# A change to a kernel

A Trainium2 kernel in raw Bass. Each change is traced through the code before it is run; then its result is given, and at the end why.

## The inputs

From the reference program:

~~~python
kernel_name = 'mk_gnn_preln_d2_gnn_r32_f0a046'
~~~

The reference program's inputs, by name, type and shape:

~~~text
x: float32 [3125, 128]
src: int32 [53125]
dst: int32 [53125]
L0_gnn_enc_w1: float32 [128, 128]
L0_gnn_enc_b1: float32 [128]
L0_gnn_enc_w2: float32 [128, 128]
L0_gnn_enc_b2: float32 [128]
L0_gnn_conv_w: float32 [5, 128, 128]
L0_gnn_gru_wih: float32 [384, 128]
L0_gnn_gru_whh: float32 [384, 128]
L0_gnn_gru_bih: float32 [384]
L0_gnn_gru_bhh: float32 [384]
L0_gnn_dec_w1: float32 [128, 128]
L0_gnn_dec_b1: float32 [128]
L0_gnn_dec_w2: float32 [128, 128]
L0_gnn_dec_b2: float32 [128]
L1_gnn_W1: float32 [256, 128]
L1_gnn_b1: float32 [256]
L1_gnn_W2: float32 [128, 256]
L1_gnn_b2: float32 [128]
~~~

## The kernel

This version passes the check below. Parts that the changes do not touch are left out, as marked.

~~~python
import concourse.bass as bass
from concourse import mybir
from contextlib import ExitStack
def gnn_kernel(nc, x, src, dst, enc_w1T, enc_b1, enc_w2T, enc_b2, conv_wT, gru_wihT, gru_whhT,
               gru_bih, gru_bhh, dec_w1T, dec_b1, dec_w2T, dec_b2, l1_w1T, l1_b1, l1_w2T, l1_b2, out):
    F32, F16, BF16, I32 = mybir.dt.float32, mybir.dt.float16, mybir.dt.bfloat16, mybir.dt.int32
    FP8 = mybir.dt.float8e3
    ALU, ACT, AX = mybir.AluOpType, mybir.ActivationFunctionType, mybir.AxisListType
    N, F = x.shape
    E = src.shape[0]
    L = conv_wT.shape[0]
    G = 3 * F
    HID = l1_w1T.shape[1]
    P = 125
    T = N // P
    assert T * P == N
    W = 4
    KW = 7
    PW = 112
    assert KW * PW * W >= N
    DP = (N + W - 1) // W * W
    NW = DP // W
    RL = 17
    NR = E // RL
    assert NR * RL == E
    SL = 128
    TR = (E - SL) // RL + 2
    NS = NR // P
    assert NS * P == NR
    J = 14
    GW = [5, 5, 4]
    NBT = KW * PW // J
    BL = 4
    BANKS = 3
    assert sum(GW) == J and PW % J == 0 and NBT % BL == 0 and BL * len(GW) % BANKS == 0
    TOP = 4096.0
    assert TOP > KW * PW * W
    LIMIT = 1000.0
    MAGIC = 12582912.0
    TC = 4
    CH = [(t, min(TC, T - t)) for t in range(0, T, TC)]
    NC = len(CH)
    NORMS = [(0, 4), (4, NC)]
# ... lines 44 to 46 left out
    table = nc.dram_tensor("edge_table", (TR, 2 * SL), I32, kind="Internal").ap()
    comb_dram = nc.dram_tensor("comb_scratch", (L, F, G), F32, kind="Internal").ap()
    ctx = ExitStack()
    with ctx:
        def sb(name, shape, dt):
            return ctx.enter_context(nc.sbuf_tensor(name, shape, dt))
        def sem(name):
            return ctx.enter_context(nc.semaphore(name))
        def carve(region, at, shape, dt):
            size = {F32: 4, I32: 4, F16: 2, BF16: 2}[dt]
            n = size
            for s in shape[1:]:
                n *= s
            v = region[0:shape[0], at:at + n].bitcast(dt)
            if len(shape) == 3:
                v = v.rearrange("p (a b) -> p a b", a=shape[1])
            if len(shape) == 4:
                v = v.rearrange("p (a b c) -> p a b c", a=shape[1], b=shape[2])
            return v
        AT = sb("AT", [128, T * DP], FP8)
        CT = sb("CT", [128, T * N + 3], FP8)
        HT = sb("HT", [128, N], F32)
        H16 = sb("H16", [128, 2, T, 2, F], F16)
        AT3 = AT[:, :].rearrange("p (t d) -> p t d", t=T)
# ... lines 71 to 97 left out
        PS = [ctx.enter_context(nc.psum_tensor(f"PS{i}", [128, 512], F32)) for i in range(8)]
        o = [0]
        def early(shape, dt):
            size = {F32: 4, I32: 4, F16: 2, BF16: 2}[dt]
            n = size
            for s in shape[1:]:
                n *= s
            v = carve(CT, o[0], shape, dt)
            o[0] += (n + 31) // 32 * 32
            return v
# ... lines 108 to 132 left out
        combS = early([128, L, G], F32)
        assert o[0] <= T * N, o[0]
        p2 = [0]
        def late(shape, dt):
            size = {F32: 4, I32: 4, F16: 2, BF16: 2}[dt]
            n = size
            for d in shape[1:]:
                n *= d
            v = carve(AT, p2[0], shape, dt)
            p2[0] += (n + 31) // 32 * 32
            return v
        w1 = late([128, HID], F32)
        w2 = late([128, HID // F, F], F32)
        l1b2 = late([128, F], F32)
        onesL = late([128, 128], F32)
        dinvB = late([128, N], F32)
        U32 = late([P, T, F], F32)
        OUT = late([P, T, F], F32)
        V16 = H16[:, 0, :, :, :]
        Z16 = late([P, T, 2 * F], F16).rearrange("p t (h f) -> p t h f", h=2)
        assert p2[0] <= T * DP
        gp = [0, 0]
        def spare(r, shape, dt):
            n = 2 if dt == F16 else 4
            for d in shape[1:]:
                n *= d
            v = carve((AT, CT)[r], gp[r], shape, dt)
            gp[r] += (n + 31) // 32 * 32
            return v
        gH, gA, gB, gD, gH1, gH2 = [spare(0, [128, N], F32) for _ in range(6)]
        gX, gU = [spare(1, [P, T, F], F32) for _ in range(2)]
        EC = E // T
        ebuf = spare(1, [1, 2, EC], I32)
        genc1, genc2 = [spare(1, [128, F], F32) for _ in range(2)]
        gcw = spare(1, [128, G], F32)
        gw1 = spare(1, [128, HID], F32)
        gw2 = spare(1, [128, HID // F, F], F32)
        gb2 = spare(1, [128, 1], F32)
        assert gp[0] <= T * DP and gp[1] <= T * N
        AGG, RB, ZB, NB, IB, TB, CB = (0, 1), 2, 3, 4, 5, 6, 7
        NBLK = T * T
        NCG = (NBLK + 3) // 4
        AHEAD = 4
        ENC = 4 * (NC + 1)
        COMB = [ENC + 2 * l for l in range(L)]
        PART = {4 * g + 10: (0, g) for g in range(NC - 1)}
        PART.update({ENC + n: cg for n, cg in enumerate(
            [(1, 0), (1, 1), (0, NC - 1)] + [(1, g) for g in range(2, NC)]
            + [(c, g) for c in range(2, AHEAD) for g in range(NC)])})
        assert max(PART) < NBT and len(PART) == AHEAD * NC
        EA, EC1, EC2, EB = 1, 6, 7, 0
        WBANK = (RB, ZB, NB)
        agg_bank = lambda q: PS[(IB, TB, CB)[q] if q < AHEAD - 1 else AGG[q % 2]]
        CPS = 8
        SPOT = [11, 14, 16, 19, 21, 24]
        CHOST = [q for q in range(AHEAD, L * NC) if 0 < q % NC < NC - 1]
        cgroups = lambda q: ([m for m in range(CPS * CHOST.index(q), CPS * CHOST.index(q) + CPS) if m < NCG]
                             if q in CHOST else [])
        table_loaded = sem("table_loaded"); samples_loaded = sem("samples_loaded")
        row_len_set = sem("row_len_set"); window_starts = sem("window_starts")
        compares_ready = sem("compares_ready"); samples_counted = sem("samples_counted")
        rows_found = sem("rows_found")
        rows_gathered = [sem(f"rows_gathered{k}") for k in range(KW)]
        keys_ready = sem("keys_ready"); keys_transposed = sem("keys_transposed")
        keys_copied = sem("keys_copied"); onehot_iotas = sem("onehot_iotas")
        onehots_ready = sem("onehots_ready"); windows_counted = sem("windows_counted")
        window_bank_free = sem("window_bank_free")
        ident_set = sem("ident_set"); ident16_set = sem("ident16_set"); gate_biases = sem("gate_biases")
        mhalf_set = sem("mhalf_set"); weights_loaded = sem("weights_loaded")
        weights2_loaded = sem("weights2_loaded"); x_loaded = sem("x_loaded"); x_reloaded = sem("x_reloaded")
        late_ones_set = sem("late_ones_set")
        variances_ready = sem("variances_ready"); roots_ready = sem("roots_ready")
        tile_normalized = sem("tile_normalized"); scales2_ready = sem("scales2_ready")
        x_transposed = sem("x_transposed"); x_copied = sem("x_copied"); enc1_product = sem("enc1_product")
        enc1_relu = sem("enc1_relu"); enc2_product = sem("enc2_product"); state_encoded = sem("state_encoded")
        encoded_transposed = sem("encoded_transposed"); encoded_copied = sem("encoded_copied")
        encoded_hi = sem("encoded_hi"); encoded_lo = sem("encoded_lo")
        comb_product = sem("comb_product"); comb_copied = sem("comb_copied"); comb_stored = sem("comb_stored")
        comb_loaded = [sem("comb_loaded0"), sem("comb_loaded1")]
        sum_ready = sem("sum_ready"); sum_copied = sem("sum_copied"); hidden_product = sem("hidden_product")
        reset_product = sem("reset_product"); update_product = sem("update_product")
        input_product = sem("input_product"); reset_gate = sem("reset_gate"); update_gate = sem("update_gate")
        new_gate = sem("new_gate"); reset_hidden = sem("reset_hidden"); new_input = sem("new_input")
        state_ready = sem("state_ready"); state_transposed = sem("state_transposed"); state_hi = sem("state_hi")
        state_lo = sem("state_lo")
        blocks_ready = sem("blocks_ready"); degree_summed = sem("degree_summed")
        blocks_copied = [sem("blocks_copied_vector"), sem("blocks_copied_scalar")]
# ... lines 220 to 251 left out
        def evac_block_group(eng, m):
            b0, nb = 4 * m, min(4, NBLK - 4 * m)
            eng.wait_ge(blocks_ready, m + 1)
            if 4 * m + nb > T * (T - 1):
                eng.wait_ge(degree_summed, T)
            if m < 2:
                eng.wait_ge(comb_stored, 16)
            o_, i_ = CT[0:P, b0 * P:(b0 + nb) * P], PS[CB][0:P, 0:nb * P]
            if m % 2 == 0:
                nc.vector.tensor_copy(o_, i_, saturate=False).then_inc(blocks_copied[0], 1)
            else:
                nc.scalar.activation(o_, i_, ACT.Copy, saturate=False).then_inc(blocks_copied[1], 1)
        def general_vector(dve):
            n = [0]
            def link(ins):
                n[0] += 1
                ins.then_inc(general_chain, 1)
                dve.wait_ge(general_chain, n[0])
            def norm(k):
                for t in range(T):
                    link(nc.vector.bn_stats(stat[0:P, 0, :], gX[:, t, :]))
                    link(nc.vector.bn_aggr(mv[0:P, t, :], stat[0:P, 0, :]))
                nc.vector.tensor_scalar(mv[0:P, :, 1], mv[0:P, :, 1], 1e-5, None, ALU.add).then_inc(gvariances_ready, 1)
                dve.wait_ge(groots_ready, k + 1)
                nc.vector.scalar_tensor_tensor(lnb[0:P, :], mv[0:P, :, 0], -1.0, lnsc[0:P, :], ALU.mult, ALU.mult
                                               ).then_inc(gnorm_ready, 1)
# ... lines 278 to 297 left out
            with dve.Fori(0, L) as l:
# ... lines 299 to 303 left out
                for c, (t0, nt) in enumerate(CH):
                    w = nt * P
                    H = gH[:, t0 * P:t0 * P + w]
# ... lines 307 to 309 left out
                    dve.wait_ge(gnew_input, l * (2 * NC) + (2 * c + 1))
                    nc.vector.tensor_tensor(rS[:, 0:w], PS[IB][:, 0:w], rS[:, 0:w], ALU.add).then_inc(gnew_input, 1)
                    dve.wait_ge(gnew_gate, l * (3 * NC) + (3 * c + 1))
                    nc.vector.tensor_tensor(H, H, nS[:, 0:w], ALU.subtract).then_inc(gnew_gate, 1)
# ... lines 314 to 317 left out
            dve.wait_ge(gstate_ready, L * NC)
            nc.vector.tensor_scalar(gH, gH, 0.0, None, ALU.max).then_inc(gstate_relu, 1)
            for c, (t0, nt) in enumerate(CH):
                y = yS[0:P, 0:nt * F].rearrange("p (t f) -> p t f", t=nt)
# ... lines 322 to 345 left out
            link(nc.vector.tensor_tensor(gA, gA, gD, ALU.mult))
            nc.vector.tensor_scalar(gA, gA, gb2[:, 0:1], None, ALU.add).then_inc(gsum2_ready, 1)
            for c, (t0, nt) in enumerate(CH):
                dve.wait_ge(gsum2_transposed, c + 1)
# ... lines 350 to 352 left out
        def general_tensor(pe):
            def to_features(k):
                for c, (t0, nt) in enumerate(CH):
                    pe.wait_ge(gtile_normalized, k * T + t0 + nt)
                    if k * NC + c >= 1:
                        pe.wait_ge(gnormal_copied, k * NC + c)
                    for j in range(nt):
                        last = nc.tensor.transpose(PS[TB][:, j * P:(j + 1) * P], gU[:, t0 + j, :], ident[0:P, 0:P])
                    last.then_inc(gnormal_transposed, 1)
# ... lines 362 to 370 left out
            with pe.Fori(0, L) as l:
                pe.wait_ge(glayer_weights, l * 16 + 16)
                pe.wait_ge(gsum_ready, l * 2 + 2)
                for c, (t0, nt) in enumerate(CH):
                    w = nt * P
                    H, A = gH[:, t0 * P:t0 * P + w], gA[:, t0 * P:t0 * P + w]
# ... lines 377 to 381 left out
                    nc.tensor.matmul(PS[NB][:, 0:w], whh[:, 2 * F:G], H, start=True, stop=True)
                    nc.tensor.matmul(PS[IB][:, 0:w], gcw[:, 2 * F:G], A, start=True, stop=True).then_inc(ggate_products, 1)
            pe.wait_ge(gstate_relu, 1)
            for c, (t0, nt) in enumerate(CH):
# ... lines 386 to 417 left out
        def general_scalar(act):
            def normalized(k):
                act.wait_ge(gnorm_ready, k + 1)
                if k:
                    act.wait_ge(gnormal_transposed, NC)
                for t in range(T):
                    nc.scalar.activation(gU[:, t, :], gX[:, t, :], ACT.Relu, bias=lnb[0:P, t:t + 1],
                                         scale=lnsc[0:P, t:t + 1]).then_inc(gtile_normalized, 1)
                for c, (t0, nt) in enumerate(CH):
                    act.wait_ge(gnormal_transposed, k * NC + c + 1)
                    nc.scalar.activation(gB[:, t0 * P:(t0 + nt) * P], PS[TB][:, 0:nt * P], ACT.Copy).then_inc(gnormal_copied, 1)
            normalized(0)
            for c, (t0, nt) in enumerate(CH):
# ... lines 431 to 461 left out
        def _(sp):
# ... lines 463 to 469 left out
            for d, v in ((enc1, enc_w1T), (enc2, enc_w2T), (convT, conv_wT.rearrange("l k m -> k l m")),
# ... lines 471 to 474 left out
                sp.dma_start(d, v).then_inc(weights_loaded, 16)
            sp.wait_ge(comb_copied, L)
            sp.dma_start(comb_dram.rearrange("l k m -> k l m"), combS).then_inc(comb_stored, 16)
            sp.wait_ge(comb_stored, 16)
            for l in range(L):
                if l >= 2:
                    sp.wait_ge(input_product, (l - 1) * NC)
                sp.dma_start(comb[:, l % 2, :], comb_dram[l, :, :]).then_inc(comb_loaded[l % 2], 16)
            sp.wait_ge(sum_ready, (L - 1) * NC)
            sp.dma_start(X32[0:P], x.rearrange("(t p) f -> p t f", p=P)).then_inc(x_reloaded, 16)
            sp.wait_ge(sum_ready, L * NC)
            sp.dma_start(w1, l1_w1T).then_inc(weights2_loaded, 16)
            sp.dma_start(w2, l1_w2T).then_inc(weights2_loaded, 16)
# ... lines 488 to 499 left out
                def edge_loads(first):
                    with sp.Fori(0, T) as k:
                        sp.wait_ge(gedges_used, first + k + 1)
                        sp.dma_start(ebuf[:, 0, :], src.rearrange("(k e) -> k e", e=EC)[bass.ds(k, 1), :]
                                     ).then_inc(gedges_loaded, 16)
                        sp.dma_start(ebuf[:, 1, :], dst.rearrange("(k e) -> k e", e=EC)[bass.ds(k, 1), :]
                                     ).then_inc(gedges_loaded, 16)
# ... lines 507 to 520 left out
        def _(pool):
# ... lines 522 to 552 left out
            for c, (t0, nt) in enumerate(CH):
# ... lines 554 to 557 left out
                pool.tensor_tensor(H16[0:P, 0, t0:t0 + nt, 1, :],
                                   yS[0:P, 0:nt * F].rearrange("p (t f) -> p t f", t=nt),
                                   H16[0:P, 0, t0:t0 + nt, 0, :], ALU.subtract).then_inc(encoded_lo, 1)
            pool.wait_ge(variances_ready, len(NORMS) + 1)
            pool.tensor_tensor(dinv[0:P, :], deg[0:P, :], mhalf[0:P, :], ALU.pow).then_inc(roots_ready, 1)
            def low_half(c):
                t0, nt = CH[c]
                pool.wait_ge(input2_hi, c + 1)
                pool.tensor_tensor(V16[0:P, t0:t0 + nt, 1, :], U32[:, t0:t0 + nt, :], V16[0:P, t0:t0 + nt, 0, :],
                                   ALU.subtract).then_inc(input2_lo, 1)
            for c, (t0, nt) in enumerate(CH):
                pool.wait_ge(variances_ready, len(NORMS) + 2 + c)
                pool.tensor_tensor(lnsc[0:P, t0:t0 + nt], mv[0:P, t0:t0 + nt, 1], mhalf[0:P, 0:nt], ALU.pow
                                   ).then_inc(roots_ready, 1)
                if c == NC - 5:
                    pool.wait_ge(sum_ready, L * NC)
                    pool.memset(onesL, 1.0).then_inc(late_ones_set, 1)
                    low_half(0)
# ... lines 576 to 586 left out
        def _(dve):
            n = [0]
            def link(ins):
                n[0] += 1
                ins.then_inc(vector_chain, 1)
                dve.wait_ge(vector_chain, n[0])
# ... lines 593 to 602 left out
            link(nc.vector.scalar_tensor_tensor(cnt, PS[1][0:PW, 0:KW], -1.0, cnt, ALU.add, ALU.add))
            nc.vector.tensor_scalar(idx, cnt, 0.0, float(TR - 1), ALU.max, ALU.min).then_inc(rows_found, 1)
            def norm_stats(t0, t1):
                for t in range(t0, t1):
                    last = nc.vector.bn_stats(stat[0:P, t - t0, :], X32[0:P, t, :])
                link(last)
                for t in range(t0, t1):
                    last = nc.vector.bn_aggr(mv[0:P, t, :], stat[0:P, t - t0, :])
                link(last)
            def first_norm(c0, c1):
                for t0, nt in CH[c0:c1]:
                    norm_stats(t0, t0 + nt)
                t0, t1 = CH[c0][0], CH[c1 - 1][0] + CH[c1 - 1][1]
                nc.vector.tensor_scalar(mv[0:P, t0:t1, 1], mv[0:P, t0:t1, 1], 1e-5, None, ALU.add).then_inc(variances_ready, 1)
            dve.wait_ge(x_loaded, 16)
            first_norm(*NORMS[0])
# ... lines 619 to 641 left out
            with dve.Fori(0, NBT // BL) as i:
                for k in range(BL):
                    dve.wait_ge(windows_counted, i * (BL * len(GW)) + (k + 1) * len(GW))
                    for oh, io, v, n_ in ((ohP, iotaP, pT, P), (ohK, iotaK, kT, W * T)):
                        last = nc.vector.tensor_tensor(
# ... lines 647 to 649 left out
            def decoder_bias(c):
                t0, nt = CH[c]
                dve.wait_ge(dec2_product, c + 1)
                y = yS[0:P, 0:nt * F].rearrange("p (t f) -> p t f", t=nt)
                nc.vector.tensor_tensor(y, PS[CB][0:P, 0:nt * F].rearrange("p (t f) -> p t f", t=nt),
                                        dec2b[0:P, :].unsqueeze(1).to_broadcast([P, nt, F]),
                                        ALU.add).then_inc(dec2_biased, 1)
            def decoded(c):
                t0, nt = CH[c]
                if c == 0:
                    dve.wait_ge(x_reloaded, 16)
                y = yS[0:P, 0:nt * F].rearrange("p (t f) -> p t f", t=nt)
                dve.wait_ge(sigmoid_ready, c + 1)
                link(nc.vector.tensor_tensor(X32[0:P, t0:t0 + nt, :], X32[0:P, t0:t0 + nt, :], y, ALU.add))
                norm_stats(t0, t0 + nt)
                nc.vector.tensor_scalar(mv[0:P, t0:t0 + nt, 1], mv[0:P, t0:t0 + nt, 1], 1e-5, None, ALU.add
                                        ).then_inc(variances_ready, 1)
            def norm_scales(c):
                t0, nt = CH[c]
                dve.wait_ge(roots_ready, len(NORMS) + 1 + c + 1)
                sc = lnsc[0:P, t0:t0 + nt]
                link(nc.vector.scalar_tensor_tensor(sc, dinv[0:P, t0:t0 + nt], S1, sc, ALU.mult, ALU.mult))
                nc.vector.scalar_tensor_tensor(lnb[0:P, t0:t0 + nt], mv[0:P, t0:t0 + nt, 0], -1.0, sc,
                                               ALU.mult, ALU.mult).then_inc(scales2_ready, 1)
            def degrees():
                dve.wait_ge(degree_summed, T)
                link(nc.vector.tensor_reduce(chk[0:P, 0:1], deg[0:P, :], AX.X, ALU.add))
                nc.vector.tensor_scalar(deg[0:P, :], deg[0:P, :], 1.0, 1.0, ALU.add, ALU.max).then_inc(variances_ready, 1)
                dve.wait_ge(roots_ready, len(NORMS) + 1)
                link(nc.vector.tensor_scalar(dinvs[0:P, :], dinv[0:P, :], S0, None, ALU.mult))
            def high_half(c):
                t0, nt = CH[c]
                dve.wait_ge(input2_ready, t0 + nt)
                nc.vector.tensor_copy(V16[0:P, t0:t0 + nt, 0, :], U32[:, t0:t0 + nt, :]).then_inc(input2_hi, 1)
            def decoded_tail():
# ... lines 685 to 694 left out
                for c in range(NC + 2):
                    if c < NC:
# ... lines 697 to 701 left out
                        nc.vector.scalar_tensor_tensor(aggS[:, 0:w], PS[AGG[(c + 1) % 2]][:, 0:w], 1.0 / S1,
                                                       dinvB[:, n0:n0 + w], ALU.mult, ALU.mult).then_inc(sum1_scaled, 1)
                    if c >= 2:
                        t0, nt = CH[c - 2]
# ... lines 706 to 711 left out
                link(nc.vector.tensor_reduce(chk[0:P, 2:3], Z16[:, :, 0, :], AX.XY, ALU.max, apply_absolute_value=True))
                nc.vector.tensor_scalar(chk[0:P, 2:3], chk[0:P, 2:3], LIMIT * S0, None, ALU.is_gt).then_inc(check_ready, 1)
                dve.wait_ge(check_summed, 1)
                nc.vector.tensor_scalar(flag_f[:, 0:1], PS[RB][0:1, 0:1], float(E), None, ALU.not_equal)
# ... lines 716 to 730 left out
            link(nc.vector.memset(chk[:, :], 0.0))
            dve.wait_ge(encoded_lo, NC)
            link(nc.vector.tensor_reduce(chk[:, 1:2], HT[:, :], AX.X, ALU.max, apply_absolute_value=True))
            link(nc.vector.tensor_scalar(chk[:, 1:2], chk[:, 1:2], LIMIT, None, ALU.is_gt))
            for l in range(L):
                for c in range(NC + 2):
# ... lines 737 to 741 left out
                    if 1 <= c <= NC:
                        n0, w = CH[c - 1][0] * P, CH[c - 1][1] * P
                        H = HT[:, n0:n0 + w]
# ... lines 745 to 751 left out
                        dve.wait_ge(input_product, q)
                        nc.vector.tensor_tensor(rS[:, 0:w], PS[IB][:, 0:w], rS[:, 0:w], ALU.add).then_inc(new_input, 1)
                    if c >= 2 and l < L - 1:
                        t0, nt = CH[c - 2]
                        dve.wait_ge(state_hi, q - 1)
                        nc.vector.scalar_tensor_tensor(
                            H16[0:P, (l + 1) % 2, t0:t0 + nt, 1, :],
                            PS[TB][0:P, 0:nt * F].rearrange("p (t f) -> p t f", t=nt), S0,
                            H16[0:P, (l + 1) % 2, t0:t0 + nt, 0, :], ALU.mult, ALU.subtract).then_inc(state_lo, 1)
                    if 1 <= c <= NC:
                        dve.wait_ge(new_gate, q)
# ... lines 763 to 785 left out
        def _(pe):
# ... lines 787 to 801 left out
            def windows(b):
                pe.wait_ge(onehots_ready, b + 1)
                j = 0
                for g, gw in enumerate(GW):
                    n = b * len(GW) + g
                    pe.wait_ge(window_bank_free, n + 1)
                    for w in range(gw):
                        last = nc.tensor.matmul(PS[WBANK[n % BANKS]][0:P, w * W * T:(w + 1) * W * T],
                                                ohP[:, b % BL, :, j], ohK[:, b % BL, :, j], start=True, stop=True)
                        j += 1
                    last.then_inc(windows_counted, 1)
            def combine(l):
                pe.wait_ge(encoded_copied, NC)
                if l >= 1:
                    pe.wait_ge(comb_copied, l)
                nc.tensor.matmul(PS[EB][:, 0:G], convT[:, l, :], wih, start=True, stop=True).then_inc(comb_product, 1)
            def encoder(s, part):
                if part == 0 and s < NC:
                    t0, nt = CH[s]
                    pe.wait_ge(tile_normalized, t0 + nt)
                    if s >= 1:
                        pe.wait_ge(x_copied, s)
                    for j in range(nt):
                        last = nc.tensor.transpose(PS[EA][:, j * P:(j + 1) * P], X32[0:P, t0 + j, :], ident[0:P, 0:P])
                    last.then_inc(x_transposed, 1)
                if part == 1 and s >= 1:
                    w = CH[s - 1][1] * P
                    pe.wait_ge(enc1_relu, s)
                    if s >= 2:
                        pe.wait_ge(state_encoded, s - 1)
                    nc.tensor.matmul(PS[EC2][:, 0:w], enc2, rS[:, 0:w], start=True, stop=True).then_inc(enc2_product, 1)
                if part == 2 and s < NC:
                    w = CH[s][1] * P
                    pe.wait_ge(x_copied, s + 1)
                    if s == 0:
                        pe.wait_ge(weights_loaded, 14 * 16)
                    else:
                        pe.wait_ge(enc1_relu, s)
                    nc.tensor.matmul(PS[EC1][:, 0:w], enc1, aggS[:, 0:w], start=True, stop=True).then_inc(enc1_product, 1)
                if part == 3 and s >= 1:
                    t0, nt = CH[s - 1]
                    pe.wait_ge(state_encoded, s)
                    if s >= 2:
                        pe.wait_ge(encoded_copied, s - 1)
                    for j in range(nt):
                        last = nc.tensor.transpose(PS[EB][0:P, j * F:(j + 1) * F],
                                                   HT[:, (t0 + j) * P:(t0 + j + 1) * P], ident[:, :])
                    last.then_inc(encoded_transposed, 1)
            def aggregate(bank, w, n0, adj, halves, c, groups=(), loops=False, ready=None, between=None):
                m = list(groups)
                for t in range(T):
                    if between is not None and t % TC == 0:
                        between(t // TC)
                    if ready is not None and t % TC == 0:
                        pe.wait_ge(*ready(t // TC))
                    for h in range(2):
                        last = nc.tensor.matmul(bank[:, 0:w], halves[0:P, t, h, :], adj[0:P, t, n0:n0 + w],
                                                start=(t == 0 and h == 0), stop=(t == T - 1 and h == 1 and not loops))
                    if m and t in SPOT:
                        block_group(m.pop(0))
                if loops:
                    t0, nt = CH[c]
                    for j in range(nt):
                        for h in range(2):
                            last = nc.tensor.matmul(bank[:, j * P:(j + 1) * P], halves[0:P, t0 + j, h, :],
                                                    ident16[0:P, 0:P], start=False, stop=(j == nt - 1 and h == 1))
                return last
            def block_group(m):
                if m == 0:
                    pe.wait_ge(sum_copied, AHEAD - 1)
                else:
                    pe.wait_ge(blocks_copied[(m - 1) % 2], (m - 1) // 2 + 1)
                b0, nb = 4 * m, min(4, NBLK - 4 * m)
                for j in range(nb):
                    tr, tc = divmod(b0 + j, T)
                    last = nc.tensor.matmul(PS[CB][0:P, j * P:(j + 1) * P], AT3[0:P, tc, tr * P:(tr + 1) * P],
                                            ident16[0:P, 0:P], start=True, stop=True)
                last.then_inc(blocks_ready, 1)
            def gates(l, q, c, groups=()):
                n0, w = CH[c][0] * P, CH[c][1] * P
                H = HT[:, n0:n0 + w]
                cl = comb[:, l % 2, :]
                pe.wait_ge(reset_gate, q) if q else pe.wait_ge(window_bank_free, NBT * len(GW) + 1)
                nc.tensor.matmul(PS[RB][:, 0:w], whh[:, 0:F], H, start=True, stop=False)
                for m in groups[0:1]:
                    block_group(m)
                pe.wait_ge(update_gate, q) if q else pe.wait_ge(window_bank_free, NBT * len(GW) + 2)
                nc.tensor.matmul(PS[ZB][:, 0:w], whh[:, F:2 * F], H, start=True, stop=False)
                pe.wait_ge(reset_hidden, q) if q else pe.wait_ge(window_bank_free, NBT * len(GW) + 3)
                nc.tensor.matmul(PS[NB][:, 0:w], whh[:, 2 * F:G], H, start=True, stop=True).then_inc(hidden_product, 1)
                for m in groups[1:2]:
                    block_group(m)
                pe.wait_ge(sum_copied, q + 1)
                if c == 0:
                    pe.wait_ge(comb_loaded[l % 2], 16 * (l // 2 + 1))
                nc.tensor.matmul(PS[RB][:, 0:w], cl[:, 0:F], aggS[:, 0:w], start=False, stop=True).then_inc(reset_product, 1)
                nc.tensor.matmul(PS[ZB][:, 0:w], cl[:, F:2 * F], aggS[:, 0:w], start=False, stop=True).then_inc(update_product, 1)
                for m in groups[2:]:
                    block_group(m)
                pe.wait_ge(new_input, q) if q else None
                nc.tensor.matmul(PS[IB][:, 0:w], cl[:, 2 * F:G], aggS[:, 0:w], start=True, stop=True).then_inc(input_product, 1)
            def decode1(c):
                n0, w = CH[c][0] * P, CH[c][1] * P
                pe.wait_ge(state_ready, (L - 1) * NC + c + 1)
                if c == 0:
                    pe.wait_ge(state_lo, (L - 1) * NC)
                else:
                    pe.wait_ge(dec1_relu, c)
                nc.tensor.matmul(PS[TB][:, 0:w], dec1[:, :], HT[:, n0:n0 + w], start=True, stop=True).then_inc(dec1_product, 1)
            def decode2(c):
                t0, nt = CH[c]
                pe.wait_ge(dec1_relu, c + 1)
                if c == 0:
                    pe.wait_ge(blocks_copied[0], (NCG + 1) // 2)
                    pe.wait_ge(blocks_copied[1], NCG // 2)
                else:
                    pe.wait_ge(dec2_biased, c)
                for j in range(nt):
                    last = nc.tensor.matmul(PS[CB][0:P, j * F:(j + 1) * F], HT[:, (t0 + j) * P:(t0 + j + 1) * P],
                                            dec2[:, :], start=True, stop=True)
                last.then_inc(dec2_product, 1)
            def state_back(l, c):
                t0, nt = CH[c]
                q = l * NC + c
                pe.wait_ge(state_ready, q + 1)
                if q >= 1:
                    pe.wait_ge(state_lo, q)
                for j in range(nt):
                    last = nc.tensor.transpose(PS[TB][0:P, j * F:(j + 1) * F],
                                               HT[:, (t0 + j) * P:(t0 + j + 1) * P], ident[:, :])
                last.then_inc(state_transposed, 1)
            def last_chunks(l):
                def step(g):
                    if g == 2:
                        gates(l, (l + 1) * NC - 1, NC - 1)
                    if g == NC - 3:
                        state_back(l, NC - 2)
                    if g == NC - 2:
                        state_back(l, NC - 1)
                return step
            def aggregate_part(q, g):
                pe.wait_ge(encoded_lo, g + 1)
                t0, nt = CH[g]
                n0, w = CH[q][0] * P, CH[q][1] * P
                for t in range(t0, t0 + nt):
                    for h in range(2):
                        last = nc.tensor.matmul(agg_bank(q)[:, 0:w], H16[0:P, 0, t, h, :], AT3[0:P, t, n0:n0 + w],
                                                start=(t == 0 and h == 0), stop=(t == T - 1 and h == 1))
                if g == NC - 1:
                    last.then_inc(sum_ready, 1)
            for b in range(NBT):
                windows(b)
                if b < ENC:
                    encoder(*divmod(b, 4))
                if b in COMB:
                    combine(COMB.index(b))
                if b in PART:
                    aggregate_part(*PART[b])
            pe.wait_ge(ident16_set, 1)
            for l in range(L):
                for c in range(NC):
                    q = l * NC + c
                    if AHEAD <= q:
                        n0, w = CH[c][0] * P, CH[c][1] * P
                        if q >= 2:
                            pe.wait_ge(sum_copied, q - 1)
                        ready = between = None
                        if c == 0 and l >= 1:
                            ready = lambda g: (state_lo, (l - 1) * NC + g + 1)
                            between = last_chunks(l - 1)
                        aggregate(agg_bank(q), w, n0, AT3, H16[:, l % 2], c, cgroups(q)[0:len(SPOT)], ready=ready,
                                  between=between).then_inc(sum_ready, 1)
                    if 1 <= c <= NC:
                        gates(l, q - 1, c - 1, cgroups(q)[len(SPOT):])
                    if 2 <= c and l < L - 1:
                        state_back(l, c - 2)
                    if l == L - 1:
                        if 2 <= c:
                            decode1(c - 2)
                        if 3 <= c:
                            decode2(c - 3)
            def last_decodes(g):
                if g == 1:
                    gates(L - 1, L * NC - 1, NC - 1)
                if g == 2:
                    decode1(NC - 2)
                    decode2(NC - 3)
                if g == 3:
                    decode1(NC - 1)
                    decode2(NC - 2)
                if g == 4:
                    decode2(NC - 1)
                if g >= 2:
                    for c in range(2 * g - 4, min(2 * g - 2, NC)):
                        column_scales(c)
            def column_scales(c):
                t0, nt = CH[c]
                if c == 0:
                    pe.wait_ge(roots_ready, len(NORMS) + 1)
                    pe.wait_ge(update_gate, L * NC)
                if c >= 2:
                    pe.wait_ge(scales_copied, c - 1)
                for j in range(nt):
                    last = nc.tensor.matmul(PS[RB + c % 2][:, j * P:(j + 1) * P],
                                            dinv[0:P, t0 + j:t0 + j + 1].to_broadcast([P, 128]),
                                            ident[0:P, 0:P], start=True, stop=True)
                last.then_inc(scales_product, 1)
            def expand(c):
                w = CH[c][1] * P
                pe.wait_ge(sum1_scaled, c + 1)
                if c == 0:
                    pe.wait_ge(weights2_loaded, 48)
                    pe.wait_ge(scales_copied, NC)
                else:
                    pe.wait_ge(expand_relu, 2 * c)
                for k in range(HID // F):
                    nc.tensor.matmul(PS[RB + k][:, 0:w], w1[:, k * F:(k + 1) * F], aggS[:, 0:w],
                                     start=True, stop=True).then_inc(expand_product, 1)
            def project(c):
                nt = CH[c][1]
                pe.wait_ge(expand_relu, 2 * (c + 1))
                if c >= 1:
                    pe.wait_ge(projected_lo, c)
                for j in range(nt):
                    for k in range(HID // F):
                        last = nc.tensor.matmul(PS[IB][0:P, j * F:(j + 1) * F],
                                                (rS, zS)[k][:, j * P:(j + 1) * P], w2[:, k, :],
                                                start=(k == 0), stop=(k == 1))
                last.then_inc(project_product, 1)
            def last_projections(g):
                if g == 1:
                    expand(NC - 1)
                if g == 2:
                    project(NC - 2)
                if g == 4:
                    project(NC - 1)
            pe.wait_ge(sum_copied, L * NC - 1)
            for c in range(NC):
                n0, w = CH[c][0] * P, CH[c][1] * P
                if c >= 2:
                    pe.wait_ge(sum1_scaled, c - 1)
                if c == 1:
                    pe.wait_ge(sum_copied, L * NC)
                aggregate(PS[AGG[(c + 1) % 2]], w, n0, CT3, V16, c, loops=True,
                          ready=(lambda g: (input2_lo, g + 1)) if c == 0 else None,
                          between=last_decodes if c == 0 else None).then_inc(sum1_ready, 1)
                if c >= 1:
                    expand(c - 1)
                if c >= 2:
                    project(c - 2)
            for c in range(NC + 1):
# ... lines 1053 to 1057 left out
                if c < NC:
# ... lines 1059 to 1063 left out
                    aggregate(PS[AGG[c % 2]], w, n0, CT3, Z16, c, loops=True,
                              ready=(lambda g: (projected_lo, g + 1)) if c == 0 else None,
                              between=last_projections if c == 0 else None).then_inc(sum2_ready, 1)
                if c >= 1:
                    nt = CH[c - 1][1]
# ... lines 1069 to 1079 left out
        def _(act):
            def decode_sig(c):
                nt = CH[c][1]
                act.wait_ge(dec2_biased, c + 1)
                nc.scalar.activation(yS[0:P, 0:nt * F], yS[0:P, 0:nt * F], ACT.Sigmoid).then_inc(sigmoid_ready, 1)
            ndeg = [0]
            def degree(t):
                if ndeg[0] == 0:
                    act.wait_ge(comb_stored, 16)
                    act.wait_ge(window_bank_free, BANKS + NBT * len(GW))
                else:
                    act.wait_ge(degree_summed, ndeg[0])
                ndeg[0] += 1
                nc.scalar.activation(CT3[0:P, T - 1, :], AT3[0:P, t, 0:N], ACT.Copy, saturate=False,
                                     accum_out=deg[0:P, t:t + 1]).then_inc(degree_summed, 1)
            def column_scales(c):
                t0, nt = CH[c]
                act.wait_ge(scales_product, c + 1)
                if c == 0:
                    act.wait_ge(sum_ready, L * NC)
                nc.scalar.activation(dinvB[:, t0 * P:(t0 + nt) * P], PS[RB + c % 2][:, 0:nt * P], ACT.Copy
                                     ).then_inc(scales_copied, 1)
            def second_input(c):
                t0, nt = CH[c]
                if c == 0:
                    act.wait_ge(sum_ready, L * NC)
                act.wait_ge(scales2_ready, c + 1)
                for t in range(t0, t0 + nt):
                    nc.scalar.activation(U32[:, t, :], X32[0:P, t, :], ACT.Relu, bias=lnb[0:P, t:t + 1],
                                         scale=lnsc[0:P, t:t + 1]).then_inc(input2_ready, 1)
            def windows(b):
                for g in range(len(GW)):
                    n = b * len(GW) + g
                    w0 = b * J + sum(GW[:g])
                    gw = min(GW[g], NW - w0)
                    act.wait_ge(windows_counted, BL * len(GW) + n + 1)
                    nc.scalar.activation(
                        AT3[0:P, :, w0 * W:(w0 + gw) * W].rearrange("p t (w d) -> p w t d", w=gw),
                        PS[WBANK[n % BANKS]][0:P, 0:gw * W * T].rearrange("p (w t d) -> p w t d", w=gw, t=T),
                        ACT.Copy, saturate=False).then_inc(window_bank_free, 1)
            def encoder(s, part):
                if part == 0 and s < NC:
                    w = CH[s][1] * P
                    act.wait_ge(x_transposed, s + 1)
                    if s >= 1:
                        act.wait_ge(enc1_product, s)
                    nc.scalar.activation(aggS[:, 0:w], PS[EA][:, 0:w], ACT.Relu).then_inc(x_copied, 1)
                if part == 1 and s >= 1:
                    n0, w = CH[s - 1][0] * P, CH[s - 1][1] * P
                    act.wait_ge(enc2_product, s)
                    nc.scalar.activation(HT[:, n0:n0 + w], PS[EC2][:, 0:w], ACT.Identity, bias=bias[:, B_E2:B_E2 + 1]
                                         ).then_inc(state_encoded, 1)
                if part == 2 and s < NC:
                    w = CH[s][1] * P
                    act.wait_ge(enc1_product, s + 1)
                    if s == 0:
                        act.wait_ge(weights_loaded, 14 * 16)
                    else:
                        act.wait_ge(enc2_product, s)
                    nc.scalar.activation(rS[:, 0:w], PS[EC1][:, 0:w], ACT.Relu, bias=bias[:, B_E1:B_E1 + 1]
                                         ).then_inc(enc1_relu, 1)
                if part == 3 and s >= 1:
                    t0, nt = CH[s - 1]
                    act.wait_ge(encoded_transposed, s)
                    if s >= 2:
                        act.wait_ge(encoded_lo, s - 1)
                    nc.scalar.activation(yS[0:P, 0:nt * F], PS[EB][0:P, 0:nt * F], ACT.Copy, scale=S0).then_inc(encoded_copied, 1)
            act.wait_ge(keys_copied, 1)
            act.sem_inc(window_bank_free, BANKS)
            def aggregated(q):
                w = CH[q % NC][1] * P
                act.wait_ge(sum_ready, q + 1)
                if q >= 1:
                    act.wait_ge(input_product, q)
                nc.scalar.activation(aggS[:, 0:w], agg_bank(q)[:, 0:w], ACT.Copy, scale=1.0 / S0).then_inc(sum_copied, 1)
            for b in range(NBT):
                windows(b)
                if b < ENC:
                    encoder(*divmod(b, 4))
                if b in COMB:
                    act.wait_ge(comb_product, COMB.index(b) + 1)
                    nc.scalar.activation(combS[:, COMB.index(b), :], PS[EB][:, 0:G], ACT.Copy).then_inc(comb_copied, 1)
                if b == ENC + 4:
                    aggregated(0)
            act.wait_ge(gate_biases, 1)
            for l in range(L):
                for c in range(NC + 2):
                    q = l * NC + c
                    if c < NC:
                        for m in cgroups(q):
                            if m % 2 == 1:
                                evac_block_group(act, m)
                        if 0 <= q - 3 < T:
                            degree(q - 3)
                        if q >= 1:
                            aggregated(q)
                    if 1 <= c <= NC:
                        w = CH[c - 1][1] * P
                        act.wait_ge(reset_product, q)
                        if q >= 2:
                            act.wait_ge(new_gate, q - 1)
                        nc.scalar.activation(rS[:, 0:w], PS[RB][:, 0:w], ACT.Sigmoid, bias=bias[:, B_R:B_R + 1]
                                             ).then_inc(reset_gate, 1)
                        act.wait_ge(update_product, q)
                        if q >= 2:
                            act.wait_ge(state_ready, q - 1)
                        nc.scalar.activation(zS[:, 0:w], PS[ZB][:, 0:w], ACT.Sigmoid, bias=bias[:, B_Z:B_Z + 1]
                                             ).then_inc(update_gate, 1)
                    if l == L - 1 and NC - 1 <= c <= NC:
                        second_input(2 * (c - NC + 1))
                    if c >= 2 and l < L - 1:
                        t0, nt = CH[c - 2]
                        act.wait_ge(state_transposed, q - 1)
                        nc.scalar.activation(H16[0:P, (l + 1) % 2, t0:t0 + nt, 0, :],
                                             PS[TB][0:P, 0:nt * F].rearrange("p (t f) -> p t f", t=nt),
                                             ACT.Copy, scale=S0).then_inc(state_hi, 1)
                    if 1 <= c <= NC:
                        act.wait_ge(new_input, q)
                        nc.scalar.activation(nS[:, 0:w], rS[:, 0:w], ACT.Tanh, bias=bias[:, B_IN:B_IN + 1]
                                             ).then_inc(new_gate, 1)
                    if l == L - 1 and c == NC - 1:
                        second_input(1)
                    if l == L - 1 and c >= 2:
                        n0, w = CH[c - 2][0] * P, CH[c - 2][1] * P
                        act.wait_ge(dec1_product, c - 1)
                        nc.scalar.activation(HT[:, n0:n0 + w], PS[TB][:, 0:w], ACT.Relu, bias=bias[:, B_D1:B_D1 + 1]
                                             ).then_inc(dec1_relu, 1)
                    if l == L - 1 and c >= 3:
                        decode_sig(c - 3)
                    if l == L - 1 and c >= NC:
                        second_input(3 + c - NC)
                        for k in range(2 * (c - NC), 2 * (c - NC) + 2):
# ... lines 1212 to 1218 left out
            for c in range(1, NC + 2):
                if c <= NC:
                    w = CH[c - 1][1] * P
                    for k in range(HID // F):
# ... lines 1223 to 1225 left out
                        nc.scalar.activation((rS, zS)[k][:, 0:w], PS[RB + k][:, 0:w], ACT.Relu,
                                             bias=bias[:, B_L1 + k:B_L1 + k + 1]).then_inc(expand_relu, 1)
                if c >= 1 and c <= NC:
                    t0, nt = CH[c - 1]
                    act.wait_ge(project_product, c)
                    for j in range(nt):
                        last = nc.scalar.activation(Z16[:, t0 + j, 0, :], PS[IB][0:P, j * F:j * F + F], ACT.Copy,
                                                    scale=dinvs[0:P, t0 + j:t0 + j + 1])
                    last.then_inc(projected_hi, 1)
            for c in range(NC):
                w = CH[c][1] * P
                act.wait_ge(sum2_ready, c + 1)
                if c >= 1:
                    act.wait_ge(sum2_transposed, c)
                nc.scalar.activation(aggS[:, 0:w], PS[AGG[c % 2]][:, 0:w], ACT.Copy, scale=1.0 / S0
                                     ).then_inc(sum2_copied, 1)
            act.wait_ge(flag_ready, 1)
            with act.If(act.value_load(flag[0:1, 0:1], min_val=0, max_val=1000) > 0):
                general_scalar(act)
_IN = ['x', 'src', 'dst', 'enc_w1T', 'enc_b1', 'enc_w2T', 'enc_b2', 'conv_wT', 'gru_wihT', 'gru_whhT',
       'gru_bih', 'gru_bhh', 'dec_w1T', 'dec_b1', 'dec_w2T', 'dec_b2', 'l1_w1T', 'l1_b1', 'l1_w2T', 'l1_b2']
def layout(inputs):
# ... lines 1248 to 1252 left out
    H = g('gru_whh').shape[1]
# ... lines 1254 to 1265 left out
def kernel(**inputs):
    import numpy as np
    import concourse.bacc as bacc
    from concourse.bass_utils import run_bass_kernel_spmd
    nc = bacc.Bacc("TRN2", target_bir_lowering=False, num_devices=1)
    arrays = layout(inputs)
    args = [nc.dram_tensor(f"in_{n}", arrays[n].shape, mybir.dt.from_np(arrays[n].dtype),
                           kind="ExternalInput").ap() for n in _IN]
    out = nc.dram_tensor("out", inputs['x'].shape, mybir.dt.float32, kind="ExternalOutput").ap()
    gnn_kernel(nc, *args, out)
    r = run_bass_kernel_spmd(nc, [{f"in_{n}": arrays[n] for n in _IN}], core_ids=[0])
    return np.asarray(r.results[0]["out"])
~~~

## The check

Each version is built for the chip and then run in the instruction-level simulator with its race detector on. The run must end, and the outputs must be finite and agree with the reference within bounds. A version can fail by a data race, a semaphore race, a deadlock, NaN or inf, wrong values, a read of memory that it has not written, or a refusal by the build. The simulator fills memory that was never written with NaN and refuses most reads of bytes that still belong to an earlier tile.

## Change 1, to the kernel above

~~~diff
--- before.py
+++ after.py
@@ -172,20 +172,14 @@
         AGG, RB, ZB, NB, IB, TB, CB = (0, 1), 2, 3, 4, 5, 6, 7
         NBLK = T * T
         NCG = (NBLK + 3) // 4
-        AHEAD = 4
         ENC = 4 * (NC + 1)
         COMB = [ENC + 2 * l for l in range(L)]
-        PART = {4 * g + 10: (0, g) for g in range(NC - 1)}
-        PART.update({ENC + n: cg for n, cg in enumerate(
-            [(1, 0), (1, 1), (0, NC - 1)] + [(1, g) for g in range(2, NC)]
-            + [(c, g) for c in range(2, AHEAD) for g in range(NC)])})
-        assert max(PART) < NBT and len(PART) == AHEAD * NC
         EA, EC1, EC2, EB = 1, 6, 7, 0
         WBANK = (RB, ZB, NB)
-        agg_bank = lambda q: PS[(IB, TB, CB)[q] if q < AHEAD - 1 else AGG[q % 2]]
+        agg_bank = lambda q: PS[AGG[q % 2]]
         CPS = 8
         SPOT = [11, 14, 16, 19, 21, 24]
-        CHOST = [q for q in range(AHEAD, L * NC) if 0 < q % NC < NC - 1]
+        CHOST = [q for q in range(4, L * NC) if 0 < q % NC < NC - 1]
         cgroups = lambda q: ([m for m in range(CPS * CHOST.index(q), CPS * CHOST.index(q) + CPS) if m < NCG]
                              if q in CHOST else [])
         table_loaded = sem("table_loaded"); samples_loaded = sem("samples_loaded")
@@ -867,9 +861,7 @@
                                                     ident16[0:P, 0:P], start=False, stop=(j == nt - 1 and h == 1))
                 return last
             def block_group(m):
-                if m == 0:
-                    pe.wait_ge(sum_copied, AHEAD - 1)
-                else:
+                if m >= 1:
                     pe.wait_ge(blocks_copied[(m - 1) % 2], (m - 1) // 2 + 1)
                 b0, nb = 4 * m, min(4, NBLK - 4 * m)
                 for j in range(nb):
@@ -939,38 +931,29 @@
                     if g == NC - 2:
                         state_back(l, NC - 1)
                 return step
-            def aggregate_part(q, g):
-                pe.wait_ge(encoded_lo, g + 1)
-                t0, nt = CH[g]
-                n0, w = CH[q][0] * P, CH[q][1] * P
-                for t in range(t0, t0 + nt):
-                    for h in range(2):
-                        last = nc.tensor.matmul(agg_bank(q)[:, 0:w], H16[0:P, 0, t, h, :], AT3[0:P, t, n0:n0 + w],
-                                                start=(t == 0 and h == 0), stop=(t == T - 1 and h == 1))
-                if g == NC - 1:
-                    last.then_inc(sum_ready, 1)
             for b in range(NBT):
                 windows(b)
                 if b < ENC:
                     encoder(*divmod(b, 4))
                 if b in COMB:
                     combine(COMB.index(b))
-                if b in PART:
-                    aggregate_part(*PART[b])
             pe.wait_ge(ident16_set, 1)
+            pe.wait_ge(window_bank_free, BANKS + NBT * len(GW))
+            pe.wait_ge(comb_copied, L)
             for l in range(L):
                 for c in range(NC):
                     q = l * NC + c
-                    if AHEAD <= q:
-                        n0, w = CH[c][0] * P, CH[c][1] * P
-                        if q >= 2:
-                            pe.wait_ge(sum_copied, q - 1)
-                        ready = between = None
-                        if c == 0 and l >= 1:
-                            ready = lambda g: (state_lo, (l - 1) * NC + g + 1)
-                            between = last_chunks(l - 1)
-                        aggregate(agg_bank(q), w, n0, AT3, H16[:, l % 2], c, cgroups(q)[0:len(SPOT)], ready=ready,
-                                  between=between).then_inc(sum_ready, 1)
+                    n0, w = CH[c][0] * P, CH[c][1] * P
+                    if q >= 2:
+                        pe.wait_ge(sum_copied, q - 1)
+                    ready = between = None
+                    if q == 0:
+                        ready = lambda g: (encoded_lo, g + 1)
+                    elif c == 0:
+                        ready = lambda g: (state_lo, (l - 1) * NC + g + 1)
+                        between = last_chunks(l - 1)
+                    aggregate(agg_bank(q), w, n0, AT3, H16[:, l % 2], c, cgroups(q)[0:len(SPOT)], ready=ready,
+                              between=between).then_inc(sum_ready, 1)
                     if 1 <= c <= NC:
                         gates(l, q - 1, c - 1, cgroups(q)[len(SPOT):])
                     if 2 <= c and l < L - 1:
@@ -1159,8 +1142,6 @@
                 if b in COMB:
                     act.wait_ge(comb_product, COMB.index(b) + 1)
                     nc.scalar.activation(combS[:, COMB.index(b), :], PS[EB][:, 0:G], ACT.Copy).then_inc(comb_copied, 1)
-                if b == ENC + 4:
-                    aggregated(0)
             act.wait_ge(gate_biases, 1)
             for l in range(L):
                 for c in range(NC + 2):
@@ -1171,8 +1152,7 @@
                                 evac_block_group(act, m)
                         if 0 <= q - 3 < T:
                             degree(q - 3)
-                        if q >= 1:
-                            aggregated(q)
+                        aggregated(q)
                     if 1 <= c <= NC:
                         w = CH[c - 1][1] * P
                         act.wait_ge(reset_product, q)
~~~

### Trace

1. The diff, hunk by hunk.
- Constants: `AHEAD` and `PART` go. `agg_bank` becomes `PS[AGG[q % 2]]`, so banks 0 and 1 serve every q, where q=0,1,2 had IB, TB, CB (5, 6, 7). `CHOST` starts at literal 4.
- `block_group`: m=0 loses `pe.wait_ge(sum_copied, AHEAD - 1)`.
- PE: `aggregate_part` and its calls between windows go. PE gains waits on `window_bank_free` and `comb_copied`. q=0..3 now go through `aggregate`, with `ready` on `encoded_lo` for q=0.
- ScalarE: `aggregated(0)` at b == ENC+4 goes, and the layer loop calls `aggregated(q)` for every q.

2. Sizes. NBT = 7*112/14 = 56. The last window has w0=780 and `gw = min(GW[g], NW - w0)`, which must be positive, so NW > 780. With `KW * PW * W >= N`, that is 3136, T=25 fits: N=3125, DP=3128, NW=782. CH has 7 chunks, the last (24,1), so NC=7 and ENC=32. NBLK=625 and NCG=157. Eight groups per host need 20 hosts; layer 0 offers q=4,5 and each later layer five, so L is at least 5. `CHOST` has the same members as before.

3. Do the increments of `sum_ready` still match? Before, q=0..3 gave one each at g == NC-1, and the loop gave the rest. Now each q gives one through `.then_inc(sum_ready, 1)`. The total stays L*NC, in q order. `sum_copied` likewise: one per `aggregated(q)`, c from 0 to 6, with q=0 now at l=0, c=0. The thresholds of SP, pool and ScalarE such as `sum_ready, L * NC` keep their meaning.

4. AT is written by ScalarE in `windows(b)` and read by the aggregates as `adj[0:P, t, n0:n0 + w]`. Is every byte there? ScalarE increments `window_bank_free` by BANKS=3 once, then 3 per b: 3+168 = 171. PE waits for `BANKS + NBT * len(GW)` = 171, the last increment. The last window writes columns 3120 to 3127, and reads stop at 3125. Every column is written before the first read.

5. H16 half 0 at q=0: `aggregate` calls ready at t=0,4,...,24, that is g=0..6, waiting `encoded_lo` 1..7. `encoded_lo` is incremented by pool's subtract, which reads the high half and writes the low. The removed `aggregate_part` used the same g+1 threshold over the same tiles. For q=1,2,3 `ready` is None, but PE has already passed `encoded_lo` 7, and nothing rewrites half 0 in layer 0: `state_hi` and `state_lo` write `(l + 1) % 2` = 1. The unguarded later trips are covered.

6. Bank 0 at q=0. Its latest earlier users are the encoder transposes (EB) and `combine`. Could the first `start=True` overwrite a product not yet copied, or meet ScalarE's read? `combine` waits `encoded_copied` NC, so the encoder copies are over. Each comb copy increments `comb_copied`, and the new `pe.wait_ge(comb_copied, L)` covers the last one, which a wait before the last product alone would not. Closed by that new line.

7. Bank 1 at q=1. Its latest earlier user is EA. ScalarE reads it for `x_copied`, and PE part 2 at s=6 executes `pe.wait_ge(x_copied, s + 1)` = 7. All seven reads precede any aggregate.

8. Reuse in the loop: q=2 writes bank 0 after `sum_copied` 1, and q=3 writes bank 1 after `sum_copied` 2. At q=20 the wait is 19, and the copy of q=18 was the 19th. At the end, `pe.wait_ge(sum_copied, L * NC - 1)` precedes the next stage's use of bank 1. The final aggregate q=L*NC-1 (34 if L=5) is in bank 0, and the stage's c=1 waits `sum_copied, L * NC` before bank 0. The alternation joins up.

9. Bank CB without the m=0 wait. The wait protected agg_bank(2)=CB, which no longer exists. The remaining earlier user is EC2: ScalarE's read increments `state_encoded`, and part 3 at s=7 waits for 7. The first group comes at q=4, and that trip already waits `sum_copied` 3, the removed threshold. TB (=EC1) is first written by `state_back(0,0)`; part 1 at s=7 waited `enc1_relu` 7. IB is written by `gates` for q=0, with no aggregate in it now. RB, ZB and NB waits of 169, 170, 171 are already met. No bank conflict follows.

10. Does the new PE wait form a cycle? ScalarE's window loop needs `windows_counted`, issued by PE before the wait; encoder products likewise; `encoded_lo` from pool; and `comb_product`, also issued before. The removed `aggregated(0)` was the only call there needing `sum_ready`. The one-hot loop's printed waits are on `windows_counted`; some of its lines are left out. ScalarE therefore reaches 171 and comb_copied L.

11. First layer trips. c=0: PE gives sum_ready 1, and ScalarE copies, giving sum_copied 1. c=1: PE aggregates q=1, then `gates(0,0,0)` waits sum_copied 1 and gives input_product 1. ScalarE's `aggregated(1)` waits sum_ready 2 and input_product 1, then copies and does the reset and update gates. c=2: PE waits sum_copied 1, aggregates, and `gates` for q=1 waits reset_gate 1, update_gate 1, reset_hidden 1, sum_copied 2 and new_input 1, all following from trip 1. `state_back(0,0)` waits state_ready 1. ScalarE at c=2 takes sum_ready 3 and input_product 2 before `state_transposed` 1; PE provides them in that order. A middle trip q=10 keeps the same relations. At q=7 `last_chunks(0)` runs gates for q=6 at g=2 and the two remaining transposes at g=4,5, before their state_lo waits. No cycle in the printed lines.

12. aggS: `aggregated(0)` overwrites the encoder's input. ScalarE waited `enc1_product` 7 in part 2 at s=6. Later overwrites wait `input_product, q`; the Trainium skill's TensorE page says MATMULs complete in program order, so the reset and update products that also read aggS are finished by then.

13. CT is overwritten at q=3 by `degree(0)`, which waits comb_stored, and from q=4 by block groups. ScalarE runs `degree(0)` after sum_ready 3, now behind encoded_lo 7 and all windows; both hosts and degree indices are unmoved. `combS` remains covered by `comb_stored`. Parts of decoded_tail, edges and the general functions are left out and add no evidence of a fault.

14. Operands of the moved matmuls are F16 and FP8 with PSUM F32 output of up to 500 columns, the forms already used for q>=4. The accumulation starts once at t=0, h=0 and stops at t=24, h=1; `cgroups(q)` is empty for q<4.

15. No fault was found. The change serializes work once interleaved with the windows and replaces each lost ordering. The riskiest new access is the first aggregate into bank 0, shared with the comb products, closed by `pe.wait_ge(comb_copied, L)`; the AT read beside it is closed by the wait for 171. The forecast is a pass, slower than before.

Verdict before the run: it passes the check (chance of passing: 95 in 100).

### Result

The version passed the check. It also gave the right result on a Trainium2 chip.

## Why change 1 passed

A near version deadlocked:

~~~text
DeadlockException: Deadlock detected!
simulate(): machine quiescent with 38 timeline(s) still parked — deadlock:
  core 0 I-1068: parked on SemWait { wait: SyncWait { sync_type: semaphore, id: 165, ant_name: Some("degree_summed"), wait_mode: sem_ge_imm, wait_value: Some(25), wait_reg: None }, receive_overhead_ns: 7 }
  core 0 I-320: parked on SemWait { wait: SyncWait { sync_type: semaphore, id: 130, ant_name: Some("variances_ready"), wait_mode: sem_ge_imm, wait_value: Some(3), wait_reg: None }, receive_overhead_ns: 35 }
[cut]
~~~

From that version to this one:

~~~diff
--- before.py
+++ after.py
@@ -180,5 +180,5 @@
         CPS = 8
         SPOT = [11, 14, 16, 19, 21, 24]
-        CHOST = [q for q in range(L * NC) if 0 < q % NC < NC - 1]
+        CHOST = [q for q in range(4, L * NC) if 0 < q % NC < NC - 1]
         cgroups = lambda q: ([m for m in range(CPS * CHOST.index(q), CPS * CHOST.index(q) + CPS) if m < NCG]
                              if q in CHOST else [])
~~~

The change removes `AHEAD`, so the easiest place to break was the start of `CHOST`. The literal 4 keeps the hosts in place.

A rule of the code decides the case. `evac_block_group` waits `degree_summed, T` once `4 * m + nb > T * (T - 1)`, first at m=150, because those blocks reach the last CT tile, which `degree` uses as scratch. ScalarE issues `degree(q - 3)` at trip q, so the 25th comes at q=27.

With `range(4, L * NC)`, layer 0 hosts only q=4 and 5. Group 150 has host index 18, which is q=30, after that degree.

With `range(L * NC)`, layer 0 hosts five, and index 18 is q=25. VectorE's evacuation of 150 then waits for 25 with at most 23 degrees issued. PE's `block_group(151)` needs that evacuation through `blocks_copied[0]`, and ScalarE stops at q=25 in `evac_block_group(act, 151)` on `blocks_ready`, so it never issues the remaining degrees.

The message fits: I-1068 is parked on `degree_summed` 25, likely VectorE's evacuation of 150. I-320 waits `variances_ready` 3, likely the pool wait that `degrees()` feeds, a consequence. The other parked timelines are cut.

The trace in hindsight. The forecast was right. Steps 2 and 13 touch the deciding place: membership of `CHOST` unchanged, "both hosts and degree indices are unmoved". Both statements hold, but neither works out q=30 against q=27, so the margin rested on comparison with the earlier code. Steps 6 to 9 correctly close banks 0, 1 and CB, and steps 10 and 11 the new waits. Steps 10 and 13 leave unseen lines open; the pass settles those that were executed for the simulator, and the separate correct chip run supports the result there.

To carry over. When a change alters or re-expresses where side work is hosted in a pipelined loop, compute the trip of the first item that waits on another per-trip series and the trip that issues that series' last increment. The host must come later when a queue that issues the series also waits in the host's trip, directly or through another engine, on that item before it issues that trip's increment.
